# A change to a kernel

A Trainium2 kernel in raw Bass. Each change is traced through the code before it is run; then its result is given, and at the end why.

## The inputs

From the reference program:

~~~python
kernel_name = 'mk_flamingo_gated_d1_seqx_r4_a84ed0'
~~~

The reference program's inputs, by name, type and shape:

~~~text
x: float32 [1, 2048, 256]
ctx_768: float32 [1, 1601, 192]
g_xattn: float32 [1]
g_ffn: float32 [1]
L0_xattn_Wq: float32 [256, 256]
L0_xattn_bq: float32 [256]
L0_xattn_Wk: float32 [192, 256]
L0_xattn_bk: float32 [256]
L0_xattn_Wv: float32 [192, 256]
L0_xattn_bv: float32 [256]
L0_xattn_W1: float32 [256, 512]
L0_xattn_b1: float32 [512]
L0_xattn_W2: float32 [512, 256]
L0_xattn_b2: float32 [256]
L0_ffn_Wg: float32 [256, 16]
L0_ffn_bg: float32 [16]
L0_ffn_w1: float32 [16, 256, 256]
L0_ffn_b1: float32 [16, 1]
L0_ffn_w2: float32 [16, 256, 256]
L0_ffn_b2: float32 [16, 1]
L0_ffn_w3: float32 [16, 256, 256]
L0_ffn_b3: float32 [16, 1]
~~~

## The kernel

This version passes the check below. Parts that the changes do not touch are left out, as marked.

~~~python
import concourse.bass as bass
from concourse import mybir
from contextlib import ExitStack
F32, BF16, U32, I32 = mybir.dt.float32, mybir.dt.bfloat16, mybir.dt.uint32, mybir.dt.int32
ALU, ACT, AX = mybir.AluOpType, mybir.ActivationFunctionType, mybir.AxisListType
T, D, C, S = 2048, 256, 192, 1601
H, DH = 16, 16
FF = 2 * D
EX, TOP = 16, 64
EPS = 1e-5
SCALE = 1.0 / DH ** 0.5
QB = 512
NB = T // QB
HG = 4
NG = H // HG
STEPS = NB * NG
# ... lines 17 to 23 stand in the diff
ACH = QT * QCHUNKS
LEAD = 1
# ... lines 26 to 31 stand in the diff
DVE_SPLITS = 5
STORES = {"k": 1, "q": 3}
# ... lines 34 to 43 left out
    return sorted(units, key=lambda u: u[0])
def spare_bank_order():
    order = [("neg", 0)]
    for n in range(STEPS):
        order += [("neg", n + 1) if u == "neg" else (u, n // NG - 1) for _, u in plan(n)]
    order += [(u, NB - 1) for _, u in MLP_UNITS + LN_UNITS]
# ... lines 50 to 55 stand in the diff
    def after(self, k):
        return Step(self.n0 + k, self.r)
    def count(self, per_step, plus=0):
        const = per_step * self.n0 + plus
        return const if self.r is None else self.r * (per_step * NG) + const
    def use(self, unit):
        k = ORDER[(unit, self.n0 if unit == "neg" else self.n0 // NG)]
        return k if self.r is None else self.r * USES_PER_BLOCK + k
    def block(self, plus=0, scale=1):
        const = (self.n0 // NG + plus) * scale
        return const if self.r is None else self.r * scale + const
    def halves(self, scale):
        const = self.n0 // 2 * scale
        return const if self.r is None else self.r * (NG // 2 * scale) + const
def wait(eng, sem, value):
    if not isinstance(value, int) or value > 0:
        eng.wait_ge(sem, value)
# ... lines 73 to 80 left out
def row_max_chunks(n0):
    out = []
    for q in range(QT):
        ahead, t = 1 + (q + LEAD) // QT, (q + LEAD) % QT
# ... lines 85 to 91 stand in the diff
            return es.enter_context(nc.sbuf_tensor(name, shape, dt))
        def pb(name, shape, dt):
            return es.enter_context(nc.psum_tensor(name, shape, dt))
        def sem(name):
            return es.enter_context(nc.semaphore(name))
# ... lines 97 to 111 stand in the diff
        xn_tv = xn_t[:, :].rearrange("p (k n) -> p k n", k=2)
        hidden = xn_t[:, 0:4 * QB].rearrange("p (m n) -> p m n", m=4)
        att_t = xn_t[:, 4 * QB:6 * QB].rearrange("p (k n) -> p k n", k=2)
        xn2_t = xn_t[:, 6 * QB:8 * QB].rearrange("p (k n) -> p k n", k=2)
        ctx_sb = sb("ctx_sb", [128, 2, S], F32)
        logits = ctx_sb[0:EX, :, :].rearrange("p k s -> p (k s)")[:, 0:T]
        wq_sb = sb("wq_sb", [128, 2, D], F32)
        wk_sb = sb("wk_sb", [CH, 2, D], F32)
        wv_sb = sb("wv_sb", [CH + 1, 2, D], F32)
        bqk = sb("bqk", [128, 2, 2], F32)
        w1_sb = sb("w1_sb", [128, 2, FF], F32)
        b1_sb = sb("b1_sb", [128, 4], F32)
        w2_sb = sb("w2_sb", [128, 4, D], F32)
        b2_sb = sb("b2_sb", [128, D], F32)
        wg_sb = sb("wg_sb", [128, 2, EX], F32)
        bg_sb = sb("bg_sb", [EX, 1], F32)
        eb_sb = sb("eb_sb", [128, 3, EX // 2], F32)
        gate_in = sb("gate_in", [128, 2], F32)
        gate = sb("gate", [128, 2], F32)
        eps = sb("eps", [128, 1], F32)
        ident = sb("ident", [128, 128], F32)
        spread = sb("spread", [128, 2, 128], F32)
# ... lines 134 to 142 left out
        rden = sb("rden", [128, QB], F32)
        pv_raw = sb("pv_raw", [128, 2, QB], F32)
        cmax = sb("cmax", [128, 2, HG * QT * 4], F32)
# ... lines 146 to 152 left out
        SPLIT = ([split_bufs(p_flat[:, i * 2 * QB * 2:(i * 2 + 2) * 2 * QB]) for i in range(2)],
                 [split_bufs(split_g[:, i, :]) for i in range(2)])
        q_scr = [dram(f"q_scr{m}", [6, 128, T], BF16) for m in range(2)]
        k_scr = [dram(f"k_scr{m}", [3, 128, S], BF16) for m in range(2)]
        xn2_scr = dram("xn2_scr", [T, D], F32)
        logit_scr = dram("logit_scr", [EX, T], F32)
        cand_scr = dram("cand_scr", [128, TOP], F32)
        cand_id_scr = dram("cand_id_scr", [128 * TOP, 1], U32)
# ... lines 161 to 185 stand in the diff
        neg_split, neg_rows = sem("neg_split"), sem("neg_rows")
        scores_ready, exp_done, pv_done, pv_out = (
            sem("scores_ready"), sem("exp_done"), sem("pv_done"), sem("pv_out"))
        att_moved, rden_ready = [sem(f"att_moved{i}") for i in range(2)], sem("rden_ready")
        x2_stored, xn2_stored, logit_stored = sem("x2_stored"), sem("xn2_stored"), sem("logit_stored")
# ... lines 191 to 209 left out
        h_out = xn_t[:, 8 * D:16 * D].rearrange("p (a n) -> p a n", a=EX // 2)
        y_out = x_in[:, EX // 2:EX, :]
        w_in = [sem(f"w_in{l}") for l in range(3)]
# ... lines 213 to 221 left out
        x_gathered = [sem(f"x_gathered{a}") for a in range(EX // 2)]
        t_filled, t_free, l_filled, l_free = sem("t_filled"), sem("t_free"), sem("l_filled"), sem("l_free")
        scattered = sem("scattered")
        chunk_off = small[:, 0:1]
        exp_off = small[0:EX, 1:2]
        neg_top = small[0:EX, 2:3]
# ... lines 228 to 264 stand in the diff
                else:
                    for j, (lo, hi) in enumerate(((0, 3), (3, 5), (5, 6))):
# ... lines 267 to 288 stand in the diff
                if s.g == 0 and s.n0 >= NG:
                    wait(sp, spare_free, Step(s.n0 - NG, s.r).use("bc1") + 1)
# ... lines 291 to 296 left out
            def store_x2(b):
                wait(sp, spare_free, b.use("w2_3") + 1)
                sp.dma_start(out[bass.ds(b.block(scale=QB), QB), :].rearrange("(t p) d -> p t d", p=128),
                             x2[:, :, :]).then_inc(x2_stored, 16)
            def store_xn2(b):
                wait(sp, ln_out, b.block(1, QT) + NB * QT)
                sp.dma_start(xn2_scr[bass.ds(b.block(scale=QB), QB), :].rearrange("(t p) d -> p t d", p=128),
                             xn2[:, :, :]).then_inc(xn2_stored, 16)
            def store_logits(b):
                wait(sp, spare_free, b.use("lg") + 1)
                sp.dma_start(logit_scr[:, bass.ds(b.block(scale=QB), QB)],
                             logits[:, bass.ds(b.block(scale=QB), QB)]).then_inc(logit_stored, 16)
# ... lines 309 to 327 stand in the diff
                prev = Step(s.n0 - NG, s.r)
# ... lines 329 to 335 stand in the diff
                    store_logits(prev)
                if s.n0 + 1 < STEPS:
                    put_neg(s.after(1))
# ... lines 339 to 354 stand in the diff
            sp.wait_ge(cand_ready, 25)
            sp.dma_start(cand_scr, cand[:, :]).then_inc(cand_stored, 16)
# ... lines 357 to 373 left out
            sp.wait_ge(token_stored, 16)
            sp.dma_start(token_exp[:, :], token_scr.rearrange("a (h j) -> j (a h)", h=2), allow_slow_non_contiguous=True
# ... lines 376 to 399 stand in the diff
                full, rest, parts = SPLIT[1][i % 2]
# ... lines 401 to 409 stand in the diff
                split(c)
            pool.wait_ge(b2_scaled, 1)
# ... lines 412 to 432 left out
            for e in range(EX):
# ... lines 434 to 439 left out
                pool.indirect_dma_start(out, bass.IndirectOffsetOnAxis(token_exp[:, e:e + 1], 0),
                                        y_out[r0:r0 + TOP, a, :], None, compute_op=ALU.add,
                                        bounds_check=T - 1).then_inc(scattered, 16)
# ... lines 443 to 450 stand in the diff
                tiles = slice(b * QT, (b + 1) * QT)
                act.activation(std[:, tiles], moments[:, tiles, 1], ACT.Sqrt, bias=eps[:, :]).then_inc(ln_std, 1)
            def transposed_x(b):
                for k in range(2):
                    act.wait_ge(xt_filled, 2 * b + k + 1)
                    act.activation(xn_tv[:, k, b * QB:(b + 1) * QB], (ps_m if k == 0 else ps_v)[:, :],
                                   ACT.Copy).then_inc(xt_free, 1)
            def projected(c):
                kind, m, c0, n = PROJ[c]
                eng, i = SPLITS_OF(c)
                full, _, parts = SPLIT[eng][i % 2]
# ... lines 462 to 487 stand in the diff
                elif what == "xt":
# ... lines 489 to 497 stand in the diff
                    act.activation(hidden[:, m, :], ps_m[:, :], ACT.Relu,
                                   bias=b1_sb[:, m:m + 1]).then_inc(spare_free, 1)
                elif name.startswith("tr"):
                    wait(act, spare_filled, b.use(name) + 1)
                    act.activation(xn2_t[:, int(name[2]), :], ps_m[:, :], ACT.Copy).then_inc(spare_free, 1)
# ... lines 503 to 509 left out
            def pv_copy(s):
# ... lines 511 to 513 left out
                act.activation(pv_raw[:, s.g % 2, :], ps_v[:, :], ACT.Copy).then_inc(pv_out, 1)
            def step(s):
                units = dict()
                for kt, name in plan(s.n0):
# ... lines 518 to 530 stand in the diff
                    if kt == 1 and s.n0 > NG and s.g == 1:
                        router_std(Step(s.n0 - NG, s.r))
# ... lines 533 to 548 left out
            act.activation(weight[:, :], top_v[:, :], ACT.Exp, bias=neg_top).then_inc(top_exp, 1)
            for g in range(2):
                for l in range(2):
                    for a4 in range(HALF):
# ... lines 553 to 559 stand in the diff
                    act.wait_ge(l_free, q + 1)
        @block.vector
        def _(dve):
            dve.memset(eps[:, :], EPS).then_inc(eps_ready, 1)
# ... lines 564 to 578 left out
            def split(c):
                kind, m, c0, n = PROJ[c]
                full, rest, parts = SPLIT[0][c % 2]
                dve.wait_ge(part1_ready, c + 1)
                dve.tensor_tensor(out=rest[:, 0:n], in0=full[:, 0:n], in1=parts[:, 0, 0:n],
                                  op=ALU.subtract).then_inc(split_v, 1)
                dve.wait_ge(split_v, 3 * c + 1)
                dve.tensor_copy(parts[:, 1, 0:n], rest[:, 0:n]).then_inc(split_v, 1)
                dve.wait_ge(split_v, 3 * c + 2)
                dve.tensor_tensor(out=parts[:, 2, 0:n], in0=rest[:, 0:n], in1=parts[:, 1, 0:n],
                                  op=ALU.subtract).then_inc(split_v, 1)
            def x_moments(b):
                dve.wait_ge(x_loaded[b], 16)
                moments_of(x_in[:, b * QT:(b + 1) * QT, :], QT * b, QT * b)
            def x_normal(b):
                if b:
# ... lines 595 to 617 stand in the diff
                if s.n0 >= 2:
                    wait(dve, spare_filled, Step(s.n0 - 2, s.r).use("neg") + 1)
# ... lines 620 to 622 left out
            def neg_to_parts(s):
# ... lines 624 to 628 left out
                dve.tensor_tensor(out=neg_rest[:, :], in0=ps_m[0:HG * QT, 0:128], in1=neg_parts[:, 0, :],
                                  op=ALU.subtract).then_inc(spare_free, 1)
                wait(dve, spare_free, s.use("neg") + 1)
                dve.tensor_copy(neg_parts[:, 1, :], neg_rest[:, :]).then_inc(neg_split, 1)
                wait(dve, neg_split, s.count(3, 2))
                dve.tensor_tensor(out=neg_parts[:, 2, :], in0=neg_rest[:, :], in1=neg_parts[:, 1, :],
# ... lines 635 to 640 stand in the diff
                    k = int(name[2])
                    wait(dve, spare_filled, b.use(name) + 1)
                    dve.tensor_tensor(out=att_t[:, k, :], in0=ps_m[:, :], in1=att_raw[:, k, :],
                                      op=ALU.mult).then_inc(spare_free, 1)
# ... lines 645 to 693 left out
            for what, i in PROLOGUE_DVE:
                if what == "xt":
                    x_normal(i)
                else:
                    q, h = i
                    for c in range(4):
                        row_max(Step(q // QT), q % QT, h, c)
# ... lines 701 to 706 stand in the diff
            for _, name in MLP_UNITS:
# ... lines 708 to 752 left out
            for g in range(2):
# ... lines 754 to 762 left out
                for a4 in range(HALF):
                    a = g * HALF + a4
                    q = (g * 3 + 2) * HALF + a4
# ... lines 766 to 785 stand in the diff
                pe.wait_ge(ln_out, QT * (b + 1))
                for k in range(2):
                    if b:
                        pe.wait_ge(xt_free, 2 * b + k - 1)
                    for t in range(QT):
                        last = pe.transpose((ps_m if k == 0 else ps_v)[:, t * 128:(t + 1) * 128],
                                            xn2[:, t, k * 128:(k + 1) * 128], ident[:, :])
# ... lines 793 to 818 stand in the diff
                    wait(pe, spare_free, s.use("neg"))
                else:
                    pe.wait_ge(xt_free, 2 * NB)
# ... lines 822 to 830 stand in the diff
                    last = pe.matmul(ps_m[:, :], spread[:, int(name[2]), :], rden[:, :], start=True, stop=True)
                elif name.startswith("w1_"):
                    m = int(name[3])
                    for k in range(2):
                        last = pe.matmul(ps_m[:, :], w1_sb[:, k, m * 128:(m + 1) * 128], att_t[:, k, :],
# ... lines 836 to 841 left out
                elif name.startswith("tr"):
                    k = int(name[2])
                    wait(pe, ln_out, b.block(1, QT) + NB * QT)
                    for t in range(QT):
                        last = pe.transpose(ps_m[:, t * 128:(t + 1) * 128], xn2[:, t, k * 128:(k + 1) * 128],
                                            ident[:, :])
                elif name == "lg":
                    for k in range(2):
                        last = pe.matmul(ps_m[0:EX, :], wg_sb[:, k, :], xn2_t[:, k, :], start=k == 0, stop=k == 1)
# ... lines 851 to 863 stand in the diff
                todo = iter(chunks)
# ... lines 865 to 867 left out
                        break
# ... lines 869 to 883 stand in the diff
                    elif s.n0:
                        times_v(s.after(-1), KT - 1)
                    for at, name in plan(s.n0):
                        if at == kt:
# ... lines 888 to 894 stand in the diff
                        pe.wait_ge(q_in, 16)
                    project(i)
                elif what == "xt":
# ... lines 898 to 905 stand in the diff
                    for c in range(4):
# ... lines 907 to 915 stand in the diff
            for _, name in MLP_UNITS + LN_UNITS:
                unit(past, name)
            pe.wait_ge(spare_free, len(ORDER))
            for g in range(2):
                for l in range(3):
                    for a4 in range(HALF):
# ... lines 922 to 931 left out
                        for k in range(2):
                            last = pe.transpose(ps_t[a4][:, k * 128:(k + 1) * 128],
                                                src[:, k * 128:(k + 1) * 128], ident[:, :])
                        last.then_inc(t_filled, 1)
                    for a4 in range(HALF):
# ... lines 937 to 949 stand in the diff
def prologue_order():
    order = [("proj", c) for c in range(4)] + [("xt", 0), ("proj", 4)] + [("proj", c) for c in range(5, 9)]
    rest = [("proj", 9), ("xt", 1), ("proj", 10), ("proj", 11), ("xt", 2), ("proj", 12), ("proj", 13),
# ... lines 953 to 960 left out
    order = [u for u in PROLOGUE if u[0] == "max" or u[0] == "xt" and u[1]]
    for b in range(1, NB):
        at = order.index(("xt", b))
# ... lines 964 to 966 left out
PROLOGUE_DVE = prologue_order_dve()
# ... lines 968 to 973 stand in the diff
    def d_major(a):
        a = np.asarray(a)
# ... lines 976 to 982 stand in the diff
        "bqk": np.stack([rows(d_major(L0_xattn_bq), 2), rows(d_major(L0_xattn_bk), 2)], axis=1),
# ... lines 984 to 1000 left out
    nc = bacc.Bacc("TRN2", target_bir_lowering=False, num_devices=1)
# ... lines 1002 to 1008 stand in the diff
    return result.results[0]["out"]
~~~

## The check

Each version is built for the chip and then run in the instruction-level simulator with its race detector on. The run must end, and the outputs must be finite and agree with the reference within bounds. A version can fail by a data race, a semaphore race, a deadlock, NaN or inf, wrong values, a read of memory that it has not written, or a refusal by the build. The simulator fills memory that was never written with NaN and refuses most reads of bytes that still belong to an earlier tile.

## Change 1, to the kernel above

~~~diff
--- before.py
+++ after.py
@@ -17,7 +17,8 @@
 QT = QB // 128
 KT = -(-S // 128)
 KLAST = S - (KT - 1) * 128
-PAIRS = 2 * KT
+TILES = HG * KT
+RING = 3
 KC = -(-S // 4)
 CHUNKS = [(c * KC, min(KC, S - c * KC)) for c in range(4)]
 QCHUNKS = HG * 4
@@ -26,6 +27,10 @@
 PARTS = 3 * DH * 2
 HM = 8
 CH = C // 2
+K_WORDS, Q_WORDS, V_WORDS = HG * S // 2, HG * QB // 2, KT * HG * (DH + 1)
+GROUP_WORDS = K_WORDS + Q_WORDS + V_WORDS
+EXPERT_WORDS = 2 * D
+FIT = [0, 0, 2 * GROUP_WORDS // EXPERT_WORDS, 3 * GROUP_WORDS // EXPERT_WORDS, 3 * EX]
 PROJ = ([("k", 0, c, n) for c, n in CHUNKS] + [("q", 0, 0, QB)] + [("k", 1, c, n) for c, n in CHUNKS]
         + [("q", 1, 0, QB)] + [("q", m, b * QB, QB) for b in range(1, NB) for m in (0, 1)])
 NPROJ = len(PROJ)
@@ -50,6 +55,13 @@
     return {key: k for k, key in enumerate(order)}
 ORDER = spare_bank_order()
 USES_PER_BLOCK = NG + len(MLP_UNITS) + len(LN_UNITS)
+def expert_dmas(layer):
+    cuts = sorted({4 * k for k in range(3 * EX // 4)} | {f for f in FIT if f < 3 * EX})
+    return sum(layer * EX <= c < (layer + 1) * EX for c in cuts)
+def ring_wait(j, per_step):
+    if j >= RING:
+        return j - RING + 1
+    return max(k for k in range(per_step) if k % RING == j) + 1 - per_step
 class Step:
     def __init__(self, n0, r=None):
         self.n0, self.r, self.g = n0, r, n0 % NG
@@ -85,7 +97,7 @@
         if n0 + ahead < STEPS:
             out += [(ahead, t, h, c) for h in range(HG) for c in range(4)]
     return out
-def flamingo(nc, x, ctx_t, wq, b_qk, wk, wv, bv, w1, b1, w2, b2, wg, bg, gates, ew, eb, out):
+def flamingo(nc, ident_c, spread_c, ones_c, ones_row, x, ctx_t, wq, b_qk, wk, wv, bv, w1, b1, w2, b2, wg, bg, gates, ew, eb, out):
     es = ExitStack()
     with es:
         def sb(name, shape, dt):
@@ -97,15 +109,16 @@
         def dram(name, shape, dt):
             return nc.dram_tensor(name, shape, dt, kind="Internal").ap()
         region = sb("region", [128, 3 * EX * 2 * D], F32)
-        used = [0]
-        def carve(words):
-            used[0] += words
-            return region[:, used[0] - words:used[0]]
-        k_rows = carve(H * S // 2).bitcast(BF16).rearrange("p (h s) -> p h s", h=H)
-        q_rows = carve(H * QB // 2).bitcast(BF16).rearrange("p (g h n) -> p g h n", g=NG, h=HG)
-        v_cols = carve(KT * H * (DH + 1)).rearrange("p (k h d) -> p k h d", k=KT, h=H)
-        p_flat = carve(4 * 2 * QB)
-        probs = p_flat.rearrange("p (s b n) -> p s b n", s=4, b=2)
+        k_rows, q_rows, v_cols = [], [], []
+        for g in range(NG):
+            at = g * GROUP_WORDS
+            k_rows.append(region[:, at:at + K_WORDS].bitcast(BF16).rearrange("p (h s) -> p h s", h=HG))
+            at += K_WORDS
+            q_rows.append(region[:, at:at + Q_WORDS].bitcast(BF16).rearrange("p (h n) -> p h n", h=HG))
+            at += Q_WORDS
+            v_cols.append(region[:, at:at + V_WORDS].rearrange("p (k h d) -> p k h d", k=KT, h=HG))
+        p_flat = region[:, NG * GROUP_WORDS:NG * GROUP_WORDS + 2 * HG * QB]
+        probs = p_flat.rearrange("p (s h n) -> p s h n", s=2, h=HG)
         w_exp = region[:, :].rearrange("p (l e k o) -> p l e k o", l=3, e=EX, k=2)
         x_in = sb("x_in", [128, T // 128, D], F32)
         xn_t = sb("xn_t", [128, 2 * T], F32)
@@ -161,25 +174,24 @@
         place_scr = dram("place_scr", [EX, TOP], U32)
         weight_scr = dram("weight_scr", [EX, TOP], F32)
         token_scr = dram("token_scr", [EX // 2, 128], U32)
-        ps_s = pb("ps_s", [128, 4, 512], F32)
-        ps_a = pb("ps_a", [128, 2, 512], F32)
+        ps_s = pb("ps_s", [128, RING, 512], F32)
+        ps_a = pb("ps_a", [128, RING, 512], F32)
         ps_v = pb("ps_v", [128, 512], F32)
         ps_m = pb("ps_m", [128, 512], F32)
         ctx_in, x_loaded, q_in, v_in, mlp_in = sem("ctx_in"), [sem(f"x_loaded{b}") for b in range(NB)], \
             sem("q_in"), sem("v_in"), sem("mlp_in")
-        v_bias_rows = sem("v_bias_rows")
         gates_in, gates_ready = sem("gates_in"), sem("gates_ready")
-        eps_ready, ident_zero, ident_ready, spread_zero, spread_ready = (
-            sem("eps_ready"), sem("ident_zero"), sem("ident_ready"), sem("spread_zero"), sem("spread_ready"))
-        ones_rows, v_ones, rden_zero = sem("ones_rows"), sem("v_ones"), sem("rden_zero")
+        eps_ready, ident_in, ones_in, v_ones, rden_zero = (
+            sem("eps_ready"), sem("ident_in"), sem("ones_in"), sem("v_ones"), sem("rden_zero"))
         b2_scaled, x_biased = sem("b2_scaled"), sem("x_biased")
         ln_stat, ln_mean, ln_std, ln_rstd, ln_out = (
             sem("ln_stat"), sem("ln_mean"), sem("ln_std"), sem("ln_rstd"), sem("ln_out"))
         xt_filled, xt_free = sem("xt_filled"), sem("xt_free")
         proj_filled, proj_free, part1_ready = sem("proj_filled"), sem("proj_free"), sem("part1_ready")
+        part2_ready = sem("part2_ready")
         split_v, split_g_s = sem("split_v"), sem("split_g_s")
         stored = [sem(f"stored{c}") for c in range(NPROJ)]
-        k_relaid = [sem(f"k_relaid{m}") for m in range(2)]
+        k_relaid = [sem(f"k_relaid{g}") for g in range(NG)]
         q_loaded = [sem(f"q_loaded{g}") for g in range(NG)]
         a_filled, a_free, neg_ready = sem("a_filled"), sem("a_free"), sem("neg_ready")
         spare_filled, spare_free = sem("spare_filled"), sem("spare_free")
@@ -228,37 +240,54 @@
         exp_sum = small[0:EX, 3:4]
         exp_rsum = small[0:EX, 4:5]
         ps_t = [ps_a[:, 0, :], ps_a[:, 1, :], ps_v[:, :], ps_m[:, :]]
+        ps_l = [ps_s[:, 0, :], ps_s[:, 1, :], ps_s[:, 2, :], ps_a[:, 2, :]]
+        tail_banks = [ps_m[:, :], ps_a[:, 0, :], ps_a[:, 1, :], ps_a[:, 2, :]]
         HALF = EX // 4
         block = es.enter_context(nc.Block())
         SPLITS_OF = lambda c: (0, c) if c < DVE_SPLITS else (1, c - DVE_SPLITS)
         NEG_DMAS, ATT_DMAS = 3 * 16, (HG + 1) * 16
+        def bank(s, name):
+            return ps_m[:, :] if s.n0 < STEPS else tail_banks[int(name[-1]) if name != "lg" else 0]
+        def first_of(name):
+            return name[:-1] + "0" if name != "lg" else name
         @block.sync
         def _(sp):
             for k in range(2):
                 sp.dma_start(ctx_sb[0:CH, k, :], ctx_t[k * CH:(k + 1) * CH, :]).then_inc(ctx_in, 16)
-            sp.dma_start(wk_sb[:, :, :], wk.rearrange("(k p) o -> p k o", k=2)).then_inc(ctx_in, 16)
-            sp.dma_start(bqk[:, :, :], b_qk).then_inc(ctx_in, 16)
-            for b in range(NB):
+                if k == 0:
+                    sp.dma_start(wk_sb[:, :, :], wk.rearrange("(k p) o -> p k o", k=2)).then_inc(ctx_in, 16)
+            def load_x(b):
                 sp.dma_start(x_in[:, b * QT:(b + 1) * QT, :],
                              x[b * QB:(b + 1) * QB, :].rearrange("(t p) d -> p t d", p=128)
                              ).then_inc(x_loaded[b], 16)
-                if b == 0:
-                    sp.dma_start(wq_sb[:, :, :], wq.rearrange("(k p) o -> p k o", k=2)).then_inc(q_in, 16)
-                    sp.dma_start(gate_in[:, :], gates).then_inc(gates_in, 16)
-            sp.dma_start(wv_sb[0:CH, :, :], wv.rearrange("(k p) o -> p k o", k=2)).then_inc(v_in, 16)
-            sp.dma_start(wv_sb[CH:CH + 1, 1, :], bv).then_inc(v_in, 16)
-            sp.dma_start(b2_sb[:, :], b2).then_inc(mlp_in, 16)
-            sp.dma_start(w1_sb[:, :, :], w1.rearrange("(k p) o -> p k o", k=2)).then_inc(mlp_in, 16)
-            sp.dma_start(b1_sb[:, :], b1).then_inc(mlp_in, 16)
-            sp.dma_start(w2_sb[:, :, :], w2.rearrange("(k p) o -> p k o", k=4)).then_inc(mlp_in, 16)
-            sp.dma_start(wg_sb[:, :, :], wg.rearrange("(k p) o -> p k o", k=2)).then_inc(mlp_in, 16)
-            sp.dma_start(bg_sb[:, :], bg).then_inc(mlp_in, 16)
-            sp.dma_start(eb_sb[:, :, :], eb).then_inc(mlp_in, 16)
+            load_x(0)
+            sp.dma_start(ident[:, :], ident_c).then_inc(ident_in, 16)
+            sp.dma_start(gate_in[:, :], gates).then_inc(gates_in, 16)
+            sp.dma_start(bqk[:, :, :], b_qk).then_inc(ctx_in, 16)
+            sp.dma_start(wq_sb[:, :, :], wq.rearrange("(k p) o -> p k o", k=2)).then_inc(q_in, 16)
+            load_x(1)
+            def load_later():
+                load_x(2)
+                load_x(3)
+                for g in range(NG):
+                    sp.dma_start(k_rows[g][PARTS:PARTS + 3, :, :].rearrange("p h s -> p (h s)"), ones_c
+                                 ).then_inc(ones_in, 16)
+                sp.dma_start(wv_sb[0:CH, :, :], wv.rearrange("(k p) o -> p k o", k=2)).then_inc(v_in, 16)
+                sp.dma_start(wv_sb[CH:CH + 1, 1, :], bv).then_inc(v_in, 16)
+                sp.dma_start(ctx_sb[CH:CH + 1, 1, :], ones_row).then_inc(v_in, 16)
+                sp.dma_start(spread[:, :, :], spread_c).then_inc(mlp_in, 16)
+                sp.dma_start(b2_sb[:, :], b2).then_inc(mlp_in, 16)
+                sp.dma_start(w1_sb[:, :, :], w1.rearrange("(k p) o -> p k o", k=2)).then_inc(mlp_in, 16)
+                sp.dma_start(b1_sb[:, :], b1).then_inc(mlp_in, 16)
+                sp.dma_start(w2_sb[:, :, :], w2.rearrange("(k p) o -> p k o", k=4)).then_inc(mlp_in, 16)
+                sp.dma_start(wg_sb[:, :, :], wg.rearrange("(k p) o -> p k o", k=2)).then_inc(mlp_in, 16)
+                sp.dma_start(bg_sb[:, :], bg).then_inc(mlp_in, 16)
+                sp.dma_start(eb_sb[:, :, :], eb).then_inc(mlp_in, 16)
             def store(c):
                 kind, m, c0, n = PROJ[c]
                 eng, i = SPLITS_OF(c)
                 parts = SPLIT[eng][i % 2][2]
-                sp.wait_ge((split_v, split_g_s)[eng], 3 * (i + 1))
+                sp.wait_ge((split_v, split_g_s)[eng], (3, 2)[eng] * (i + 1))
                 if kind == "k":
                     sp.dma_start(k_scr[m][:, :, c0:c0 + n].rearrange("j p n -> p j n"),
                                  parts[:, :, 0:n]).then_inc(stored[c], 16)
@@ -267,22 +296,24 @@
                         sp.dma_start(q_scr[m][lo:hi, :, c0:c0 + n].rearrange("j p n -> p j n"),
                                      parts[:, j:j + 1, 0:n].broadcast_to([128, hi - lo, n])
                                      ).then_inc(stored[c], 16)
-            def relay_k(c):
-                _, m, c0, n = PROJ[c]
-                sp.wait_ge(stored[c], 16)
-                for row, parts in ((0, 3), (3, 2), (5, 1)):
-                    sp.dma_start(k_rows[row * DH:(row + parts) * DH, m * HM:(m + 1) * HM, c0:c0 + n],
-                                 k_scr[m][0:parts, :, c0:c0 + n].rearrange("j (d h) n -> (j d) h n", h=HM)
-                                 ).then_inc(k_relaid[m], 16)
+            def relay_k(m):
+                for c in range(NPROJ):
+                    if PROJ[c][:2] == ("k", m):
+                        sp.wait_ge(stored[c], 16)
+                for g in range(2):
+                    for row, parts in ((0, 3), (3, 2), (5, 1)):
+                        src = k_scr[m][0:parts, :, :].rearrange("j (d h) n -> (j d) h n", h=HM)
+                        sp.dma_start(k_rows[2 * m + g][row * DH:(row + parts) * DH, :, :],
+                                     src[:, g * HG:(g + 1) * HG, :]).then_inc(k_relaid[2 * m + g], 16)
             def load_q(s):
                 m, h0 = s.g * HG // HM, s.g * HG % HM
-                sp.dma_start(q_rows[0:PARTS, s.g, :, :],
+                sp.dma_start(q_rows[s.g][0:PARTS, :, :],
                              q_scr[m].rearrange("j (d h) n -> (j d) h n", h=HM)
                              [:, h0:h0 + HG, bass.ds(s.block(scale=QB), QB)]).then_inc(q_loaded[s.g], 16)
             def put_neg(s):
                 sp.wait_ge(neg_split, s.count(3, 3))
                 for j in range(3):
-                    sp.dma_start(q_rows[PARTS + j:PARTS + j + 1, s.g, :, :].rearrange("p h n -> p (h n)"),
+                    sp.dma_start(q_rows[s.g][PARTS + j:PARTS + j + 1, :, :].rearrange("p h n -> p (h n)"),
                                  neg_parts[:, j, :]).then_inc(neg_rows, 16)
             def move_attention(s):
                 wait(sp, pv_out, s.count(1, 1))
@@ -309,19 +340,32 @@
             first_second_half = next(c for c in range(NPROJ) if PROJ[c][:2] == ("q", 1))
             for c in range(first_second_half + 1):
                 store(c)
-                if c and PROJ[c - 1][0] == "k":
-                    relay_k(c - 1)
-                if PROJ[c][0] == "q":
+                if PROJ[c][0] == "k" and PROJ[c + 1][0] == "q":
+                    relay_k(PROJ[c][1])
+                if c == 4:
                     sp.wait_ge(stored[c], 48)
-                    if PROJ[c][1] == 0:
-                        load_q(Step(0))
-                        load_q(Step(1))
+                    load_q(Step(0))
+                    load_q(Step(1))
+                    load_later()
+            sp.wait_ge(stored[first_second_half], 48)
             for c in range(first_second_half + 1, NPROJ):
                 store(c)
             put_neg(Step(0))
+            def load_experts(groups, upto):
+                for u in range(FIT[groups], FIT[upto]):
+                    l, e = u // EX, u % EX
+                    if u == FIT[groups] or e == 0 or e % 4 == 0:
+                        n = min(4 - e % 4, FIT[upto] - u)
+                        sp.dma_start(w_exp[:, l, e:e + n, :, :].rearrange("p e k o -> p (e k) o"),
+                                     ew[l][e:e + n, :, :].rearrange("e (k p) o -> p (e k) o", k=2)
+                                     ).then_inc(w_in[l], 16)
             def step(s):
                 if s.n0 >= 1:
                     move_attention(s.after(-1))
+                if s.n0 == STEPS - 2:
+                    load_experts(0, 2)
+                if s.n0 == STEPS - 1:
+                    load_experts(2, 3)
                 if s.n0 == 1:
                     for c in range(first_second_half + 1, NPROJ):
                         sp.wait_ge(stored[c], 48)
@@ -329,7 +373,7 @@
                 if s.n0 > NG and s.g == 1:
                     store_x2(prev)
                 if s.n0 + 2 < STEPS:
-                    wait(sp, scores_ready, s.count(PAIRS, -PAIRS))
+                    wait(sp, scores_ready, s.count(TILES, -TILES))
                     load_q(s.after(2))
                 if s.n0 > NG and s.g == 1:
                     store_xn2(prev)
@@ -339,16 +383,10 @@
             run_steps(sp, step)
             last = Step(STEPS - 1)
             move_attention(last)
-            sp.wait_ge(pv_done, KT * STEPS)
-            for l in range(3):
-                for k in range(2):
-                    sp.dma_start(w_exp[:, l, :, k, :],
-                                 ew[l][:, k * 128:(k + 1) * 128, :].rearrange("e p o -> p e o")
-                                 ).then_inc(w_in[l], 16)
-                if l == 0:
-                    store_x2(last)
-                    store_xn2(last)
-                    store_logits(last)
+            load_experts(3, 4)
+            store_x2(last)
+            store_xn2(last)
+            store_logits(last)
             sp.wait_ge(logit_stored, 16 * NB)
             sp.dma_start(chunk_logits[:, :], logit_scr.rearrange("e (c n) -> (e c) n", c=8)
                          ).then_inc(chunk_in, 16)
@@ -376,24 +414,6 @@
                          ).then_inc(token_exp_in, 16)
         @block.gpsimd
         def _(pool):
-            pool.memset(ident[:, :], 0.0).then_inc(ident_zero, 1)
-            pool.wait_ge(ident_zero, 1)
-            pool.affine_select(out=ident[:, :], in_=ident[:, :], compare_op=ALU.not_equal, fill=1.0, base=0,
-                               pattern=[[-1, 128]], channel_multiplier=1).then_inc(ident_ready, 1)
-            pool.wait_ge(ident_ready, 1)
-            pool.memset(k_rows[PARTS:PARTS + 3, :, :], 1.0).then_inc(ones_rows, 1)
-            pool.wait_ge(ones_rows, 1)
-            pool.memset(ctx_sb[CH:CH + 1, 1, :], 1.0).then_inc(v_bias_rows, 1)
-            pool.wait_ge(v_bias_rows, 1)
-            pool.memset(v_cols[:, :, :, :], 1.0).then_inc(v_ones, 1)
-            pool.memset(spread[:, :, :], 0.0).then_inc(spread_zero, 1)
-            pool.wait_ge(spread_zero, 1)
-            pool.affine_select(out=spread[:, :, :].rearrange("p k (h d) -> p k h d", d=DH),
-                               in_=spread[:, :, :].rearrange("p k (h d) -> p k h d", d=DH),
-                               compare_op=ALU.not_equal, fill=1.0, base=0,
-                               pattern=[[-HM, 2], [-1, HM], [0, DH]], channel_multiplier=1
-                               ).then_inc(spread_ready, 1)
-            pool.memset(rden[:, :], 0.0).then_inc(rden_zero, 1)
             def split(c):
                 kind, m, c0, n = PROJ[c]
                 i = c - DVE_SPLITS
@@ -401,9 +421,7 @@
                 pool.wait_ge(part1_ready, c + 1)
                 pool.tensor_tensor(out=rest[:, 0:n], in0=full[:, 0:n], in1=parts[:, 0, 0:n],
                                    op=ALU.subtract).then_inc(split_g_s, 1)
-                pool.wait_ge(split_g_s, 3 * i + 1)
-                pool.tensor_copy(parts[:, 1, 0:n], rest[:, 0:n]).then_inc(split_g_s, 1)
-                pool.wait_ge(split_g_s, 3 * i + 2)
+                pool.wait_ge(part2_ready, i + 1)
                 pool.tensor_tensor(out=parts[:, 2, 0:n], in0=rest[:, 0:n], in1=parts[:, 1, 0:n],
                                    op=ALU.subtract).then_inc(split_g_s, 1)
             for c in range(DVE_SPLITS, NPROJ):
@@ -443,8 +461,6 @@
             pool.wait_ge(scattered, 16 * EX)
         @block.scalar
         def _(act):
-            act.wait_ge(gates_in, 16)
-            act.activation(gate[:, :], gate_in[:, :], ACT.Tanh).then_inc(gates_ready, 1)
             act.wait_ge(eps_ready, 1)
             def block_std(b):
                 act.wait_ge(ln_mean, QT * (b + 1))
@@ -462,26 +478,41 @@
                 act.wait_ge(proj_filled, c + 1)
                 if i >= 2:
                     act.wait_ge(stored[c - 2], 16 * STORES[PROJ[c - 2][0]])
-                act.activation(full[:, 0:n], ps_s[:, c % 4, 0:n], ACT.Identity,
+                act.activation(full[:, 0:n], ps_s[:, c % RING, 0:n], ACT.Identity,
                                bias=bqk[:, 0 if kind == "q" else 1, m:m + 1]).then_inc(proj_free, 1)
                 act.wait_ge(proj_free, c + 1)
                 act.activation(parts[:, 0, 0:n], full[:, 0:n], ACT.Copy).then_inc(part1_ready, 1)
+                if c > DVE_SPLITS:
+                    second_part(c - 1)
+            def second_part(c):
+                i, n = c - DVE_SPLITS, PROJ[c][3]
+                _, rest, parts = SPLIT[1][i % 2]
+                act.wait_ge(split_g_s, 2 * i + 1)
+                act.activation(parts[:, 1, 0:n], rest[:, 0:n], ACT.Copy).then_inc(part2_ready, 1)
             def values(v):
                 keys = 128 if v < KT - 1 else KLAST
                 act.wait_ge(proj_filled, NPROJ + v + 1)
                 if v == 0:
-                    act.wait_ge(v_ones, 1)
-                act.activation(v_cols[0:keys, v, :, 0:DH],
-                               ps_s[0:keys, (NPROJ + v) % 4, 0:D].rearrange("p (h d) -> p h d", h=H),
-                               ACT.Copy).then_inc(proj_free, 1)
+                    act.wait_ge(v_ones, NG)
+                for g in range(NG):
+                    cols = slice(g * HG * DH, (g + 1) * HG * DH)
+                    last = act.activation(v_cols[g][0:keys, v, :, 0:DH],
+                                          ps_s[0:keys, (NPROJ + v) % RING, cols].rearrange("p (h d) -> p h d", h=HG),
+                                          ACT.Copy)
+                last.then_inc(proj_free, 1)
+            act.wait_ge(gates_in, 16)
+            act.activation(gate[:, :], gate_in[:, :], ACT.Tanh).then_inc(gates_ready, 1)
             act.wait_ge(ctx_in, 64)
-            for c in range(4):
+            projected(0)
+            block_std(0)
+            for c in range(1, 4):
                 projected(c)
-            block_std(0)
             transposed_x(0)
             for what, i in PROLOGUE[5:]:
                 if what == "proj":
                     projected(i)
+                    if i == NPROJ - 1:
+                        second_part(i)
                     if i == 8:
                         for b in range(1, NB):
                             block_std(b)
@@ -489,9 +520,10 @@
                     transposed_x(i)
                 elif what == "v":
                     values(i)
-            act.wait_ge(mlp_in, 16 * 7)
+            act.wait_ge(mlp_in, 16 * 8)
             def unit(s, name):
                 b = Step(s.n0 - NG, s.r)
+                ps_m = bank(s, name)
                 if name.startswith("w1_"):
                     m = int(name[3])
                     wait(act, spare_filled, b.use(name) + 1)
@@ -518,13 +550,12 @@
                     units.setdefault(kt, []).append(name)
                 for kt in range(KT):
                     keys = 128 if kt < KT - 1 else KLAST
-                    for hp in range(2):
-                        j = 2 * kt + hp
-                        wait(act, scores_ready, s.count(PAIRS, j + 1))
-                        if hp == 0 and s.n0 * KT + kt >= 2:
+                    for h in range(HG):
+                        j = HG * kt + h
+                        wait(act, scores_ready, s.count(TILES, j + 1))
+                        if h == 0 and s.n0 * KT + kt >= 2:
                             wait(act, pv_done, s.count(KT, kt - 1))
-                        slot = (s.g * PAIRS + j) % 4
-                        act.activation(probs[0:keys, slot, :, :], ps_s[0:keys, 2 * hp:2 * hp + 2, :], ACT.Exp,
+                        act.activation(probs[0:keys, (s.g * KT + kt) % 2, h, :], ps_s[0:keys, j % RING, :], ACT.Exp,
                                        scale=SCALE).then_inc(exp_done, 1)
                     if kt == 0 and s.n0 >= 1:
                         pv_copy(s.after(-1))
@@ -553,7 +584,7 @@
                         a = g * HALF + a4
                         q = (g * 3 + l) * HALF + a4
                         act.wait_ge(l_filled, q + 1)
-                        act.activation(h_out[:, a, :], ps_s[:, a4, 0:D], ACT.Relu,
+                        act.activation(h_out[:, a, :], ps_l[a4][:, 0:D], ACT.Relu,
                                        bias=eb_sb[:, l, a:a + 1]).then_inc(l_free, 1)
                 for a4 in range(HALF):
                     q = (g * 3 + 2) * HALF + a4
@@ -595,23 +626,23 @@
                     dve.wait_ge(xt_filled, 2 * b)
                 dve.wait_ge(ln_mean, QT * (b + 1))
                 normalise(x_in[:, b * QT:(b + 1) * QT, :], b, QT * b)
-            for c in range(4):
+            dve.memset(rden[:, :], 0.0).then_inc(rden_zero, 1)
+            for g in range(NG):
+                dve.memset(v_cols[g][:, :, :, DH:DH + 1], 1.0).then_inc(v_ones, 1)
+            x_moments(0)
+            split(0)
+            x_normal(0)
+            for c in range(1, 5):
                 split(c)
-            x_moments(0)
-            x_normal(0)
-            split(4)
             for b in range(1, NB):
                 x_moments(b)
-            dve.wait_ge(mlp_in, 16 * 7)
-            dve.wait_ge(gates_ready, 1)
-            dve.tensor_scalar(b2_sb[:, :], b2_sb[:, :], gate[:, 0:1], None, ALU.mult).then_inc(b2_scaled, 1)
             def row_max(s, t, h, c):
                 g_local = (t * HG + h) * 4 + c
                 if g_local == 0 and s.n0 >= 2:
                     wait(dve, neg_ready, s.count(1, -1))
                 wait(dve, a_filled, s.count(ACH, g_local + 1))
                 col = (h * QT + t) * 4 + c
-                dve.reduce_max(cmax[:, s.g % 2, col:col + 1], ps_a[:, g_local % 2, 0:CHUNKS[c][1]],
+                dve.reduce_max(cmax[:, s.g % 2, col:col + 1], ps_a[:, g_local % RING, 0:CHUNKS[c][1]],
                                AX.X).then_inc(a_free, 1)
             def neg_max(s):
                 wait(dve, a_free, s.count(ACH, ACH))
@@ -635,6 +666,7 @@
                                   op=ALU.subtract).then_inc(neg_split, 1)
             def unit(s, name):
                 b = Step(s.n0 - NG, s.r)
+                ps_m = bank(s, name)
                 if name == "neg":
                     neg_to_parts(s.after(1))
                 elif name.startswith("bc"):
@@ -701,6 +733,9 @@
                     if i == (QT - 1, HG - 1):
                         neg_max(Step(0))
             neg_to_parts(Step(0))
+            dve.wait_ge(mlp_in, 16 * 8)
+            dve.wait_ge(gates_ready, 1)
+            dve.tensor_scalar(b2_sb[:, :], b2_sb[:, :], gate[:, 0:1], None, ALU.mult).then_inc(b2_scaled, 1)
             run_steps(dve, step)
             last, past = Step(STEPS - 1), Step(STEPS)
             denominators(last)
@@ -766,20 +801,20 @@
                     dve.wait_ge(l_filled, q + 1)
                     if q == 2 * HALF:
                         dve.wait_ge(weight_in, 16)
-                    dve.tensor_scalar(y_out[:, a, :], ps_s[:, a4, 0:D], eb_sb[:, 2, a:a + 1],
+                    dve.tensor_scalar(y_out[:, a, :], ps_l[a4][:, 0:D], eb_sb[:, 2, a:a + 1],
                                       weight_slot[:, a:a + 1], ALU.add, ALU.mult).then_inc(l_free, 1)
         @block.tensor
         def _(pe):
             def project(c):
                 kind, m, c0, n = PROJ[c]
-                if c >= 4:
-                    pe.wait_ge(proj_free, c - 3)
+                if c >= RING:
+                    pe.wait_ge(proj_free, c - RING + 1)
                 w, src = (wk_sb, ctx_sb) if kind == "k" else (wq_sb, xn_tv)
                 rows = CH if kind == "k" else 128
                 if kind == "q":
                     pe.wait_ge(xt_free, 2 * (c0 // QB) + 2)
                 for k in range(2):
-                    last = pe.matmul(ps_s[:, c % 4, 0:n], w[0:rows, k, m * 128:(m + 1) * 128],
+                    last = pe.matmul(ps_s[:, c % RING, 0:n], w[0:rows, k, m * 128:(m + 1) * 128],
                                      src[0:rows, k, c0:c0 + n], start=k == 0, stop=k == 1)
                 last.then_inc(proj_filled, 1)
             def transpose_x(b):
@@ -793,26 +828,23 @@
                     last.then_inc(xt_filled, 1)
             def values(v):
                 keys = 128 if v < KT - 1 else KLAST
-                pe.wait_ge(proj_free, NPROJ + v - 3)
+                pe.wait_ge(proj_free, NPROJ + v - RING + 1)
                 for k in range(2):
                     rows = CH + k
-                    last = pe.matmul(ps_s[0:keys, (NPROJ + v) % 4, 0:D], ctx_sb[0:rows, k, v * 128:v * 128 + keys],
+                    last = pe.matmul(ps_s[0:keys, (NPROJ + v) % RING, 0:D], ctx_sb[0:rows, k, v * 128:v * 128 + keys],
                                      wv_sb[0:rows, k, :], start=k == 0, stop=k == 1)
                 last.then_inc(proj_filled, 1)
             def row_max(s, t, h, c):
                 g_local = (t * HG + h) * 4 + c
                 if g_local == 0:
                     wait(pe, q_loaded[s.g], s.block(1, 16))
-                    if s.n0 == 0:
-                        pe.wait_ge(k_relaid[0], 12 * 16)
-                    if s.n0 == HM // HG:
-                        pe.wait_ge(k_relaid[1], 12 * 16)
-                if s.n0 or g_local >= 2:
-                    wait(pe, a_free, s.count(ACH, g_local - 1))
+                    if s.n0 < NG:
+                        pe.wait_ge(k_relaid[s.n0], 3 * 16)
+                if s.n0 or g_local >= RING:
+                    wait(pe, a_free, s.count(ACH, ring_wait(g_local, ACH)))
                 c0, n = CHUNKS[c]
-                head = s.g * HG + h
-                pe.matmul(ps_a[:, g_local % 2, 0:n], q_rows[0:PARTS, s.g, h, t * 128:(t + 1) * 128],
-                          k_rows[0:PARTS, head, c0:c0 + n], start=True, stop=True).then_inc(a_filled, 1)
+                pe.matmul(ps_a[:, g_local % RING, 0:n], q_rows[s.g][0:PARTS, h, t * 128:(t + 1) * 128],
+                          k_rows[s.g][0:PARTS, h, c0:c0 + n], start=True, stop=True).then_inc(a_filled, 1)
             def transpose_neg(s):
                 wait(pe, neg_ready, s.count(1, 1))
                 if s.n0:
@@ -822,9 +854,10 @@
                 pe.transpose(ps_m[0:HG * QT, 0:128], negmax[:, s.g % 2, :], ident[:, :]).then_inc(spare_filled, 1)
             def unit(s, name):
                 b = Step(s.n0 - NG, s.r)
+                ps_m = bank(s, name)
                 if name == "neg":
                     return transpose_neg(s.after(1))
-                wait(pe, spare_free, b.use(name))
+                wait(pe, spare_free, b.use(name if s.n0 < STEPS else first_of(name)))
                 if name.startswith("bc"):
                     if name == "bc0":
                         wait(pe, rden_ready, b.block(1))
@@ -851,13 +884,12 @@
                 last.then_inc(spare_filled, 1)
             def times_v(s, kt):
                 keys = 128 if kt < KT - 1 else KLAST
-                wait(pe, exp_done, s.count(PAIRS, 2 * kt + 2))
+                wait(pe, exp_done, s.count(TILES, HG * (kt + 1)))
                 if kt == 0 and s.n0:
                     wait(pe, pv_out, s.count(1))
                 for h in range(HG):
-                    slot = (s.g * PAIRS + 2 * kt + h // 2) % 4
-                    last = pe.matmul(ps_v[32 * h:32 * h + DH + 1, :], v_cols[0:keys, kt, s.g * HG + h, :],
-                                     probs[0:keys, slot, h % 2, :], start=kt == 0, stop=kt == KT - 1)
+                    last = pe.matmul(ps_v[32 * h:32 * h + DH + 1, :], v_cols[s.g][0:keys, kt, h, :],
+                                     probs[0:keys, (s.g * KT + kt) % 2, h, :], start=kt == 0, stop=kt == KT - 1)
                 last.then_inc(pv_done, 1)
             def step(s):
                 chunks = row_max_chunks(s.n0)
@@ -869,15 +901,13 @@
                 for kt in range(KT):
                     keys = 128 if kt < KT - 1 else KLAST
                     for h in range(HG):
-                        j = 2 * kt + h // 2
-                        if h % 2 == 0 and s.n0 * PAIRS + j >= 2:
-                            wait(pe, exp_done, s.count(PAIRS, j - 1))
+                        j = HG * kt + h
+                        if s.n0 * TILES + j >= RING:
+                            wait(pe, exp_done, s.count(TILES, ring_wait(j, TILES)))
                         if kt == 0 and h == 0:
                             wait(pe, neg_rows, s.count(NEG_DMAS, NEG_DMAS))
-                        mm = pe.matmul(ps_s[0:keys, h, :], k_rows[0:PARTS + 3, s.g * HG + h, kt * 128:kt * 128 + keys],
-                                       q_rows[0:PARTS + 3, s.g, h, :], start=True, stop=True)
-                        if h % 2:
-                            mm.then_inc(scores_ready, 1)
+                        pe.matmul(ps_s[0:keys, j % RING, :], k_rows[s.g][0:PARTS + 3, h, kt * 128:kt * 128 + keys],
+                                  q_rows[s.g][0:PARTS + 3, h, :], start=True, stop=True).then_inc(scores_ready, 1)
                         next_chunk()
                     if kt:
                         times_v(s, kt - 1)
@@ -888,7 +918,7 @@
                             unit(s, name)
                     next_chunk()
             pe.wait_ge(ctx_in, 64)
-            pe.wait_ge(ident_ready, 1)
+            pe.wait_ge(ident_in, 16)
             for what, i in PROLOGUE:
                 if what == "proj":
                     if PROJ[i][0] == "q":
@@ -898,8 +928,7 @@
                     transpose_x(i)
                 elif what == "v":
                     if i == 0:
-                        pe.wait_ge(v_in, 32)
-                        pe.wait_ge(v_bias_rows, 1)
+                        pe.wait_ge(v_in, 48)
                     values(i)
                 else:
                     q, h = i
@@ -907,9 +936,8 @@
                         row_max(Step(q // QT), q % QT, h, c)
             transpose_neg(Step(0))
             pe.wait_ge(proj_free, NPROJ + KT)
-            pe.wait_ge(ones_rows, 1)
-            pe.wait_ge(mlp_in, 16 * 7)
-            pe.wait_ge(spread_ready, 1)
+            pe.wait_ge(ones_in, 16 * NG)
+            pe.wait_ge(mlp_in, 16 * 8)
             run_steps(pe, step)
             last, past = Step(STEPS - 1), Step(STEPS)
             times_v(last, KT - 1)
@@ -937,13 +965,13 @@
                         a = g * HALF + a4
                         q = (g * 3 + l) * HALF + a4
                         if a4 == 0 and g == 0:
-                            pe.wait_ge(w_in[l], 32)
+                            pe.wait_ge(w_in[l], 16 * expert_dmas(l))
                         pe.wait_ge(t_free, q + 1)
                         if q >= HALF:
                             pe.wait_ge(l_free, q - HALF + 1)
                         for k in range(2):
                             for e2 in range(2):
-                                last = pe.matmul(ps_s[e2 * TOP:(e2 + 1) * TOP, a4, 0:D],
+                                last = pe.matmul(ps_l[a4][e2 * TOP:(e2 + 1) * TOP, 0:D],
                                                  h_in[:, a, k, e2 * TOP:(e2 + 1) * TOP],
                                                  w_exp[:, l, 2 * a + e2, k, :], start=k == 0, stop=k == 1)
                         last.then_inc(l_filled, 1)
@@ -968,6 +996,7 @@
 def kernel(x, ctx_768, g_xattn, g_ffn, L0_xattn_Wq, L0_xattn_bq, L0_xattn_Wk, L0_xattn_bk, L0_xattn_Wv,
            L0_xattn_bv, L0_xattn_W1, L0_xattn_b1, L0_xattn_W2, L0_xattn_b2, L0_ffn_Wg, L0_ffn_bg, L0_ffn_w1,
            L0_ffn_b1, L0_ffn_w2, L0_ffn_b2, L0_ffn_w3, L0_ffn_b3):
+    import ml_dtypes
     import numpy as np
     import concourse.bacc as bacc
     from concourse.bass_utils import run_bass_kernel_spmd
@@ -976,7 +1005,12 @@
         return a.reshape(-1, 2, HM, DH).transpose(0, 1, 3, 2).reshape(-1, D)
     def rows(a, k):
         return np.asarray(a).reshape(k, 128).T
+    head_of_row = np.arange(D).reshape(2, 128) // DH
     arrays = {
+        "ident": np.eye(128, dtype=np.float32),
+        "spread": (np.arange(128)[:, None, None] == head_of_row).astype(np.float32),
+        "ones": np.ones((3, HG * S), ml_dtypes.bfloat16),
+        "ones_row": np.ones((1, S), np.float32),
         "x": np.asarray(x)[0],
         "ctx_t": np.asarray(ctx_768)[0].T,
         "wq": d_major(L0_xattn_Wq),
@@ -1002,7 +1036,7 @@
     ap = {k: nc.dram_tensor("in_" + k, v.shape, mybir.dt.from_np(v.dtype), kind="ExternalInput").ap()
           for k, v in arrays.items()}
     out = nc.dram_tensor("out", (1, T, D), F32, kind="ExternalOutput").ap()
-    flamingo(nc, ap["x"], ap["ctx_t"], ap["wq"], ap["bqk"], ap["wk"], ap["wv"], ap["bv"], ap["w1"], ap["b1"],
+    flamingo(nc, ap["ident"], ap["spread"], ap["ones"], ap["ones_row"], ap["x"], ap["ctx_t"], ap["wq"], ap["bqk"], ap["wk"], ap["wv"], ap["bv"], ap["w1"], ap["b1"],
              ap["w2"], ap["b2"], ap["wg"], ap["bg"], ap["gates"], (ap["ew1"], ap["ew2"], ap["ew3"]), ap["eb"],
              out.rearrange("o t d -> (o t) d"))
     result = run_bass_kernel_spmd(nc, [{"in_" + k: v for k, v in arrays.items()}], core_ids=[0])
~~~

### Trace

1. Hunks in order.
- Constants: `TILES`=52, `RING`=3; `K_WORDS`=3202, `Q_WORDS`=1024, `V_WORDS`=884, `GROUP_WORDS`=5110, `FIT`=[0,0,19,29,48].
- Helpers `expert_dmas` and `ring_wait`; four host-constant arguments.
- `region` becomes per-group `k_rows/q_rows/v_cols`, with `probs` as [2,4,512].
- PSUM: `ps_s` 4 to 3 banks, `ps_a` 2 to 3. Semaphores swapped; `k_relaid` is per group.
- SP: load order, `load_later`, `relay_k(m)`, `load_experts` in steps 14, 15 and the tail.
- Pool: constants removed, split shortened. ACT: `second_part`, per-group values, per-head exp.
- DVE: memsets, reordered splits, later `b2_scaled`. PE: ring waits. Tail units rotate over `tail_banks`; the expert layers use `ps_l`.
- Host: ident, spread, ones, ones_row.

2. Space. The groups take 4*5110=20440 words and `p_flat` 4096, so 24536 words against the region's 3*16*512=24576. It fits. The bf16 view of 3202 words is 6404=4*1601 elements. PSUM is 3+3+1+1=8 banks, exactly full.

3. Do the constants exist before their readers? `ident` comes by DMA and PE has `pe.wait_ge(ident_in, 16)`. The spread array compares the partition with `(k*128+row)//16`, the same head number that the removed select built. `mlp_in` now counts spread, b2, w1, b1, w2, wg, bg, eb: eight, and all three printed waits say `16 * 8`. `v_in` counts wv, bv and `ones_row`: 48, matched. `ones_in` counts four, waited as `16 * NG` before any score; row max reads only rows 0:96. `ctx_in` is still two ctx halves, wk and bqk: 64.

4. Column DH of `v_cols`: DVE memsets it in four instructions, and ACT waits `v_ones` at `NG`. ACT writes columns 0:DH and PE reads 17 columns over `0:keys`, so every read byte has a writer. PE waits `proj_free` 29. Only the last of four ACT copies carries the increment; the Trainium skill states that ScalarE's queue is strict FIFO and an engine-attached update fires on completion, which supports the earlier three being finished.

5. Prologue cycle? ACT: `projected(0)`, `block_std(0)`, projected 1..3. DVE: `x_moments(0)`, `split(0)`, `x_normal(0)`, splits 1..4. `block_std(0)` needs only `x_loaded[0]` and moments, which precede `split(0)`. `projected(2)` needs `stored[0]`, hence `split(0)`, which needs only `part1_ready` 1. SP at c=3 waits for stores 0..3, then at c=4 `stored[4]`, then loads x blocks 2 and 3. The ACT stop for those blocks is after `projected(8)`. `projected(7)` needs `stored[5]`, issued after `load_later`, which has no wait. No cycle appears.

6. The three-party split. Pool increments twice per c, matching `(3, 2)[eng]`. For c=5, i=0: first subtract gives 1; ACT waits `2 * i + 1`=1 inside `projected(6)`; `part2_ready` becomes 1; pool's last subtract gives 2; SP stores. `projected(7)` waits `stored[5]`, whose middle part was issued in `projected(6)`. For c=9, i=4: the part is made in `projected(10)`, SP waits 10. For c=15 the explicit `second_part(i)` supplies the last. Pool's read of its own `rest` is ordered through ACT's wait and `part2_ready`. Buffer reuse two trips later is held by `stored[c-2]`.

7. K relay. `relay_k(0)` runs at c=3, `relay_k(1)` at c=8, each giving three DMAs per group: 48, as PE waits. The source `(j d)` merges (16*8*S=128*S) and the slice of four heads matches the destination [rows,4,1601]. Q for block 0, half 1 is read only after the wait on `stored[9]`.

8. Score ring. j=3 waits `exp_done` 52n+1, j=51 waits 52n+49. At a new step, banks 0,1,2 were last used by tiles 51,49,50, and `ring_wait` gives 0,-2,-1 for these. First step: j=0..2 unwaited, after `proj_free` 29 frees the banks. Probs slot is `(g*13+kt)%2`; 4*13 is even, so parity holds over blocks, and exp of tile T waits for pv of T-2.
Deadlock? Scores at kt, h=3 need exp 4kt, which needs times_v(kt-2), issued after the scores of kt-1. At kt=0 of step n, exp 0 needs the previous step's pv 11, issued already; `pv_copy` comes after the four exps and its times_v follows scores 0..3. This holds.

9. One tightening: scores kt+1, h=3 now need ACT past its units of kt, including `router_std` at kt=1, so one row-max chunk is held back. Whether DVE needs that chunk before it gives that mean lies in lines left out; the ACT units printed wait only for PE fills issued earlier.

10. Row-max ring: 64%3=1; j=0,1,2 wait 64n+0,-2,-1. PE and DVE index with the same `g_local % RING`. Chunks per step are 64 and `next_chunk` is called 65 times.

11. Expert loads over live groups? Units 0..18 cover words up to 9728, inside groups 0 and 1 (10220). They issue in step 14 after `move_attention(13)`, which waits `pv_out` 14; that follows every matmul of step 13. Later chunks concern step 15, group 3. Units 19..28 end at 14848, inside 15330, after step 14's pv. Units 29..47 follow `pv_out` 16, so `probs` and group 3 are finished. Late `load_q` targets group 3 only.
DMA counts: layer 0 starts 0,4,8,12; layer 1 starts 16,19,20,24,28,29; layer 2 starts 32,36,40,44. `expert_dmas` returns 4,6,4 from the cuts. Equal.

12. Tail banks. `w1_k` uses bank k after `spare_free` reaches `use("w1_0")`, so both bc results are consumed. w2 waits for all four w1, tr for all w2, lg for both tr; the printed bc, w1 and tr freers are one engine per group, while the w2 and lg handlers are left out. `ps_a` banks carry no row max: DVE's last reduction precedes `neg_max(15)`, whose `neg_ready` PE awaited in step 14. All handlers take the local `ps_m = bank(s, name)`. Then PE waits `len(ORDER)` before `ps_t` and `ps_l`, which are disjoint: `ps_a` 0,1, `ps_v`, `ps_m` against `ps_s` 0..2 and `ps_a` 2.

13. `b2_scaled` moves after `neg_to_parts(Step(0))`; its pool reader waits for it, and pool's splits come first. No printed prologue wait depends on pool's bias.

14. Weighing: no printed line leaves an unordered access, wrong count or unwritten byte. The riskiest new access is the expert load over groups 0 and 1 while attention still runs; `wait(sp, pv_out, s.count(1, 1))` closes it. The remaining doubt is the schedule of step 9 and the single increment of step 4. The forecast is a pass.

Verdict before the run: it passes the check (chance of passing: 80 in 100).

### Result

The version passed the check.

## Why change 1 passed

A near version failed with a data race:

~~~text
RaceCondition: Single-core race (core 0)
WRITE(region) without proper synchronization with prior op WRITE(region) that updates k_relaid2 to 16, but this WRITE only waited on k_relaid2 >= 0. Both are SDMA packets (numbered per (queue, engine) ring, over the whole run, in the order their producers registered them): prior is packets on HWDGE queue of SP (qSPDynamicHW) engines 0,1,2,3,4,5,6,7,8,9,10,11,12,13,14,15 (#45 on engine 0); current is packets on HWDGE queue of SP (qSPDynamicHW) engines 0,1,2,3,4,5,6,7,8,9,10,11,12,13,14,15 (#54 on engine 0): same ring (engine 0), but no packet from #45 up to (not including) #54 carries DMB or WB [cut]
[cut]
~~~

From that version to this one:

~~~diff
--- before.py
+++ after.py
@@ -341,5 +341,5 @@
             for c in range(first_second_half + 1):
                 store(c)
-                if PROJ[c + 1][0] == "q":
+                if PROJ[c][0] == "k" and PROJ[c + 1][0] == "q":
                     relay_k(PROJ[c][1])
                 if c == 4:
~~~

The easiest place to break is the call to `relay_k`. `PROJ` holds "k" at 0 to 3, "q" at 4, "k" at 5 to 8, then "q" from 9 on. `first_second_half` is 9, so the loop runs c = 0 to 9.

With `if PROJ[c][0] == "k" and PROJ[c + 1][0] == "q":` the call fires at c=3 for half 0 and at c=8 for half 1. Each group of `k_rows` is therefore relaid once, by three DMAs into separate rows, and PE's `pe.wait_ge(k_relaid[s.n0], 3 * 16)` counts exactly those.

The near version tested only `PROJ[c + 1][0] == "q"`. At c=9 both `PROJ[9]` and `PROJ[10]` are "q", so `relay_k(1)` ran again and rewrote groups 2 and 3. Its waits are on `stored[c]`, which order the scratch source, not the earlier write of `region`. The message fits: two writes of `region`, the prior one updating `k_relaid2`, the later having waited on `k_relaid2 >= 0`. The exact pair is likely the first DMA of group 2 in each call: six relay DMAs plus three of `store(9)` match #45 to #54.

The rule comes from the message and the Trainium skill's DMA page: sharing a ring does not order two DMAs' writes; a completion wait does. What a chip would do is not run.

The trace in hindsight. The forecast was right. Step 7 decided this hazard: "`relay_k(0)` runs at c=3, `relay_k(1)` at c=8" is correct, but it did not quote the `"k"` test or try c=9, and step 14 ranked the expert load as riskiest instead.

Step 9, "one row-max chunk is held back": two `next_chunk()` calls are, the one after h=3 and the one ending that kt.
Step 10, "Chunks per step are 64": step 14 has 48 and step 15 none, because of `if n0 + ahead < STEPS`.

Step 9 left its schedule doubt on left-out lines; the pass settles it for the simulator. Step 4's single increment was likewise accepted there. Step 12's order of tail units rests on left-out lists.

To carry over. When a per-chunk DMA relay becomes one relay per half, enumerate every loop index that meets the trigger, including the last one, since a repeated DMA into the same rows needs a completion wait even on the same queue.
